# Relation layer edge loop: scores and weights in groups of four steps, computed one group ahead of use

A Trainium2 kernel in raw Bass, reviewed for correctness before it was run.

## The reference

~~~python
import numpy as np
import jax
import jax.numpy as jnp
def _softmax(x, axis=-1):
    return jax.nn.softmax(x, axis=axis)
def _gelu(x):
    return jax.nn.gelu(x, approximate=True)
def _silu(x):
    return jax.nn.silu(x)
def _sigmoid(x):
    return jax.nn.sigmoid(x)
def _layernorm(x, axis=-1, eps=1e-05):
    m = jnp.mean(x, axis=axis, keepdims=True)
    v = jnp.var(x, axis=axis, keepdims=True)
    return (x - m) / jnp.sqrt(v + eps)
def _scatter_add(tgt, idx, src, axis=0):
    return tgt.at[idx].add(src)
def _segment_sum(src, seg, n):
    return jax.ops.segment_sum(src, seg, n)
kernel_name = 'mk_gnn_resnorm_d2_gnn_r16_ec6294'
def setup_inputs(seed: int=0):
    np.random.seed(seed)
    _w = jnp.asarray
    def _rec_inputs():
        import jax
        import jax.numpy as jnp
        _gk = jax.random.key(seed)
        x = -8.776e-05 + 1 * jax.random.normal(jax.random.fold_in(_gk, 1), (6250, 256), jnp.float32)
        src = jax.random.randint(jax.random.fold_in(_gk, 2), (100000,), 0, 6250, jnp.int32)
        dst = jnp.minimum((6250 * jax.random.uniform(jax.random.fold_in(_gk, 3), (100000,)) ** 2.0).astype(jnp.int32), 99999)
        _o = jnp.argsort(dst, stable=True)
        src = src[_o]
        dst = dst[_o]
        edge_type_200 = jax.random.randint(jax.random.fold_in(_gk, 13), (100000,), 0, 200, jnp.int32)
        return (x, src, dst, edge_type_200)
    x, src, dst, edge_type_200 = _rec_inputs()
    def _L0_gnn_setup():
        import jax, jax.numpy as jnp
        import numpy as np
        N = 1250
        E = 20000
        D_IN = 256
        HID = 64
        HEADS = 4
        D_OUT = 256
        EPS = 1e-05
        SLOPE = 0.2
        def _gat(x, src, dst, W, a_src, a_dst, b, heads, ch, concat):
            n = x.shape[0]
            h = (x @ W).reshape(n, heads, ch)
            es = (h * a_src).sum(-1)
            ed = (h * a_dst).sum(-1)
            e = jax.nn.leaky_relu(es[src] + ed[dst], SLOPE)
            m = jax.ops.segment_max(e, dst, num_segments=n)
            w = jnp.exp(e - m[dst])
            den = jax.ops.segment_sum(w, dst, num_segments=n)
            alpha = w / den[dst]
            msg = h[src] * alpha[:, :, None]
            out = jax.ops.segment_sum(msg, dst, num_segments=n)
            out = out.reshape(n, heads * ch) if concat else out.mean(axis=1)
            return out + b
        def _layernorm(x, g, b):
            mu = x.mean(-1, keepdims=True)
            v = ((x - mu) ** 2).mean(-1, keepdims=True)
            return (x - mu) * jax.lax.rsqrt(v + EPS) * g + b
        key = jax.random.key(seed)
        ks = jax.random.split(key, 10)
        def glorot(k, shape):
            fan_in, fan_out = (shape[0], int(np.prod(shape[1:])))
            s = np.sqrt(2.0 / (fan_in + fan_out)).astype(np.float32)
            return jax.random.normal(k, shape, dtype=jnp.float32) * s
        x = jax.random.normal(ks[0], (N, D_IN), dtype=jnp.float32)
        edge_index = jax.random.randint(ks[1], (2, E), 0, N, dtype=jnp.int64)
        return {'x': x, 'edge_index': edge_index, 'W1': glorot(ks[2], (D_IN, HEADS * HID)), 'a1_src': glorot(ks[3], (HEADS, HID)), 'a1_dst': glorot(ks[4], (HEADS, HID)), 'b1': jnp.zeros((HEADS * HID,), jnp.float32), 'ln_g': jnp.ones((HEADS * HID,), jnp.float32), 'ln_b': jnp.zeros((HEADS * HID,), jnp.float32), 'W2': glorot(ks[5], (HEADS * HID, D_OUT)), 'a2_src': glorot(ks[6], (1, D_OUT)), 'a2_dst': glorot(ks[7], (1, D_OUT)), 'b2': jnp.zeros((D_OUT,), jnp.float32)}
    _L0_gnn_all = _L0_gnn_setup()
    _L0_gnn_in = {k: v for k, v in _L0_gnn_all.items() if k in ('W1', 'a1_src', 'a1_dst', 'b1', 'ln_g', 'ln_b', 'W2', 'a2_src', 'a2_dst', 'b2')}
    del _L0_gnn_all
    def _L1_gnn_setup():
        import jax, jax.numpy as jnp
        import numpy as np
        N, D, E, R = (3125, 256, 40000, 200)
        if __name__ == '__main__':
            out = reference(**setup_inputs())
            print(out.shape, out.dtype)
        key = jax.random.key(seed)
        ks = jax.random.split(key, 12)
        def xavier(k, shape, gain=np.sqrt(2.0)):
            fan_in, fan_out = (shape[0], shape[1])
            bound = gain * np.sqrt(6.0 / (fan_in + fan_out))
            return jax.random.uniform(k, shape, jnp.float32, -bound, bound)
        return {'h': jax.random.normal(ks[0], (N, D), jnp.float32), 'rel_emb': jax.random.normal(ks[1], (R, D), jnp.float32) * 0.1, 'weight_neighbor': xavier(ks[2], (D, D)), 'a': xavier(ks[3], (3 * D, 1)), 'W3': xavier(ks[4], (3 * D, 3 * D)), 'loop_weight': xavier(ks[5], (D, D)), 'evolve_loop_weight': xavier(ks[6], (D, D)), 'src': jax.random.randint(ks[7], (E,), 0, N, jnp.int32), 'dst': jax.random.randint(ks[8], (E,), 0, N, jnp.int32), 'etype': jax.random.randint(ks[9], (E,), 0, R, jnp.int32)}
    _L1_gnn_all = _L1_gnn_setup()
    _L1_gnn_in = {k: v for k, v in _L1_gnn_all.items() if k in ('rel_emb', 'weight_neighbor', 'a', 'W3', 'loop_weight', 'evolve_loop_weight')}
    del _L1_gnn_all
    return {'x': x, 'src': src, 'dst': dst, 'edge_type_200': edge_type_200, 'L0_gnn_W1': _L0_gnn_in['W1'], 'L0_gnn_a1_src': _L0_gnn_in['a1_src'], 'L0_gnn_a1_dst': _L0_gnn_in['a1_dst'], 'L0_gnn_b1': _L0_gnn_in['b1'], 'L0_gnn_ln_g': _L0_gnn_in['ln_g'], 'L0_gnn_ln_b': _L0_gnn_in['ln_b'], 'L0_gnn_W2': _L0_gnn_in['W2'], 'L0_gnn_a2_src': _L0_gnn_in['a2_src'], 'L0_gnn_a2_dst': _L0_gnn_in['a2_dst'], 'L0_gnn_b2': _L0_gnn_in['b2'], 'L1_gnn_rel_emb': _L1_gnn_in['rel_emb'], 'L1_gnn_weight_neighbor': _L1_gnn_in['weight_neighbor'], 'L1_gnn_a': _L1_gnn_in['a'], 'L1_gnn_W3': _L1_gnn_in['W3'], 'L1_gnn_loop_weight': _L1_gnn_in['loop_weight'], 'L1_gnn_evolve_loop_weight': _L1_gnn_in['evolve_loop_weight']}
def reference(x, src, dst, edge_type_200, L0_gnn_W1, L0_gnn_a1_src, L0_gnn_a1_dst, L0_gnn_b1, L0_gnn_ln_g, L0_gnn_ln_b, L0_gnn_W2, L0_gnn_a2_src, L0_gnn_a2_dst, L0_gnn_b2, L1_gnn_rel_emb, L1_gnn_weight_neighbor, L1_gnn_a, L1_gnn_W3, L1_gnn_loop_weight, L1_gnn_evolve_loop_weight):
    import jax
    import jax.numpy as jnp
    def _L0_gnn_ref(x, edge_index, W1, a1_src, a1_dst, b1, ln_g, ln_b, W2, a2_src, a2_dst, b2):
        import jax, jax.numpy as jnp
        import numpy as np
        N = 1250
        E = 20000
        D_IN = 256
        HID = 64
        HEADS = 4
        D_OUT = 256
        EPS = 1e-05
        SLOPE = 0.2
        def _gat(x, src, dst, W, a_src, a_dst, b, heads, ch, concat):
            n = x.shape[0]
            h = (x @ W).reshape(n, heads, ch)
            es = (h * a_src).sum(-1)
            ed = (h * a_dst).sum(-1)
            e = jax.nn.leaky_relu(es[src] + ed[dst], SLOPE)
            m = jax.ops.segment_max(e, dst, num_segments=n)
            w = jnp.exp(e - m[dst])
            den = jax.ops.segment_sum(w, dst, num_segments=n)
            alpha = w / den[dst]
            msg = h[src] * alpha[:, :, None]
            out = jax.ops.segment_sum(msg, dst, num_segments=n)
            out = out.reshape(n, heads * ch) if concat else out.mean(axis=1)
            return out + b
        def _layernorm(x, g, b):
            mu = x.mean(-1, keepdims=True)
            v = ((x - mu) ** 2).mean(-1, keepdims=True)
            return (x - mu) * jax.lax.rsqrt(v + EPS) * g + b
        loops = jnp.arange(N, dtype=edge_index.dtype)
        src = jnp.concatenate([edge_index[0], loops])
        dst = jnp.concatenate([edge_index[1], loops])
        h = _gat(x, src, dst, W1, a1_src, a1_dst, b1, HEADS, HID, True)
        h = jax.nn.relu(_layernorm(h, ln_g, ln_b))
        out = _gat(h, src, dst, W2, a2_src, a2_dst, b2, 1, D_OUT, False)
        return out
    def _L1_gnn_ref(h, rel_emb, weight_neighbor, a, W3, loop_weight, evolve_loop_weight, src, dst, etype):
        import jax, jax.numpy as jnp
        import numpy as np
        N, D, E, R = (3125, 256, 40000, 200)
        if __name__ == '__main__':
            out = reference(**setup_inputs())
            print(out.shape, out.dtype)
        n, d = h.shape
        e = src.shape[0]
        in_deg = jax.ops.segment_sum(jnp.ones((e,), h.dtype), dst, num_segments=n)
        loop_message = jnp.where((in_deg > 0)[:, None], h @ loop_weight, h @ evolve_loop_weight)
        W = (W3 @ a)[:, 0]
        w_src, w_dst, w_rel = (W[:d], W[d:2 * d], W[2 * d:])
        rel_e = rel_emb[etype]
        score = h[src] @ w_src + h[dst] @ w_dst + rel_e @ w_rel
        alpha = jnp.exp(jax.nn.leaky_relu(score))[:, None]
        alpha = alpha / jnp.sum(alpha, axis=1, keepdims=True)
        msg = (h[src] + rel_e) @ weight_neighbor * alpha
        agg = jax.ops.segment_sum(msg, dst, num_segments=n)
        node_repr = jax.nn.relu(agg) + loop_message
        return node_repr
    edge_index = jnp.stack([src, dst])
    x = _layernorm(x + _L0_gnn_ref(x, edge_index, L0_gnn_W1, L0_gnn_a1_src, L0_gnn_a1_dst, L0_gnn_b1, L0_gnn_ln_g, L0_gnn_ln_b, L0_gnn_W2, L0_gnn_a2_src, L0_gnn_a2_dst, L0_gnn_b2), axis=-1)
    x = _layernorm(x + _L1_gnn_ref(x, L1_gnn_rel_emb, L1_gnn_weight_neighbor, L1_gnn_a, L1_gnn_W3, L1_gnn_loop_weight, L1_gnn_evolve_loop_weight, src, dst, edge_type_200), axis=-1)
    return x
_drawn_inputs = setup_inputs
def setup_inputs(seed=0):
    import zlib
    import numpy as np
    out = dict(_drawn_inputs(seed))
    spreads = {'L0_gnn_b1': (0.0, 0.1),
     'L0_gnn_ln_g': (1.0, 0.2),
     'L0_gnn_ln_b': (0.0, 0.1),
     'L0_gnn_b2': (0.0, 0.1)}
    factors = {}
    for name, (base, spread) in spreads.items():
        noise = np.random.default_rng([zlib.crc32(name.encode()), seed]).standard_normal(out[name].shape)
        drawn = base * np.exp(spread * noise) if base else spread * noise
        out[name] = jnp.asarray(drawn.astype(out[name].dtype))
    for name, factor in factors.items():
        out[name] = (out[name] * factor).astype(out[name].dtype)
    return out
~~~

## The kernel before

This version passed the check below.

Parts that the change does not touch are left out, as marked.

~~~python
from contextlib import ExitStack
import concourse.bass as bass
from concourse import mybir
F32 = mybir.dt.float32
BF16 = mybir.dt.bfloat16
I32 = mybir.dt.int32
ALU = mybir.AluOpType
ACT = mybir.ActivationFunctionType
AX_X = mybir.AxisListType.X
P = 128
N, D, E = 6250, 256, 100000
NB = -(-N // P)
NFULL, NLAST = N // P, N % P
TILES = -(-E // P)
TPR = 7
RW = TPR * P
ROWS = -(-TILES // TPR)
EFULL, ELAST = E // RW, E % RW
U = 16
H = U // 2
TURNS = -(-(TILES + NB - 1) // U)
STEPS = TURNS * U
HALF = STEPS // 2
NCH = -(-STEPS // P)
SELF = 1250
SELFB = -(-SELF // P)
HEADS, HID = 4, 64
REL = 200
LC = 8
BIG = 1e30
PAD_DST = 8191
NODE_U = 7
NODE_TURNS = NB // NODE_U
EPS = 1e-5
assert HALF * 2 == STEPS and HALF <= 512
assert NODE_TURNS * NODE_U == NB and EFULL == ROWS - 1 and ROWS * TPR >= TILES
assert RW % (4 * LC) == 0 and STEPS % (4 * U) == 0
class Chain:
    def __init__(self, eng, sem, base=0):
        self.eng, self.sem, self.base, self.n = eng, sem, base, 0
    def __call__(self, ins):
        ins.then_inc(self.sem, 1)
        self.n += 1
        self.eng.wait_ge(self.sem, self.base + self.n)
def after(eng, sem, value):
    if not (isinstance(value, int) and value <= 0):
        eng.wait_ge(sem, value)
def settled(eng, passed):
    eng.sem_inc(passed, 1)
def blocks_of(k, engine, i):
    steps = k.block_of[0:1, i * U:(i + 1) * U] if isinstance(i, int) else k.block_of[0:1, bass.ds(i * U, U)]
    return k.nc.values_load_multi_w_load_instructions(
        steps, engines=[engine], min_val=0, max_val=NB - 1,
        skip_runtime_bounds_check_because="step s = tile + block, with 0 <= tile < TILES counted up to s")[1]
def turns(eng, n, body):
    body(0)
    with eng.Fori(1, n - 1) as i:
        body(i)
    body(n - 1)
def program(nc, a, out):
    with ExitStack() as top:
        k = Kernel(nc, a, out, top)
        edge_structure(k)
        first_projection(k)
        with ExitStack() as ctx:
            acc = gat_layer(k, ctx, HEADS, k.h1_d)
# ... lines 67 to 73 left out
class Kernel:
    def __init__(self, nc, a, out, ctx):
# ... lines 76 to 78 left out
        self.passed = ctx.enter_context(nc.semaphore("waits_passed"))
        sb = self.sb
        self.h1_d = nc.dram_tensor("h1_rows", (NB * P, D), F32, kind="Internal").ap()
        self.h2_d = nc.dram_tensor("h2_rows", (NB * P, D), F32, kind="Internal").ap()
        self.x1_d = nc.dram_tensor("x1_rows", (NB * P, D + 1), F32, kind="Internal").ap()
        self.dlo_d = nc.dram_tensor("dst_local_by_step", (NCH * P, P), BF16, kind="Internal").ap()
        self.elo_d = nc.dram_tensor("relation_by_step", (NCH * P, P), BF16, kind="Internal").ap()
        self.slo_d = nc.dram_tensor("src_low_by_column", (RW, ROWS), BF16, kind="Internal").ap()
# ... lines 87 to 102 left out
    def sb(self, ctx, name, shape, dt=F32):
        return ctx.enter_context(self.nc.sbuf_tensor(self.fresh(name), shape, dt))
    def psum(self, ctx, name, shape, dt=F32):
        return ctx.enter_context(self.nc.psum_tensor(self.fresh(name), shape, dt))
    def sem(self, name):
        self.sems.append(self.nc.alloc_semaphore(name=self.fresh(name)))
# ... lines 109 to 117 left out
def edge_structure(k):
    k.phase()
    nc, sb, sem = k.nc, k.sb, k.sem
    with ExitStack() as ctx:
# ... lines 122 to 142 left out
        s_dve, s_ge, s_one = sem("dve"), sem("begun"), sem("ones")
        s_cnt, s_sel, s_exp, s_evac = sem("counted"), sem("steptile"), sem("expanded"), sem("evacuated")
        s_dst = sem("dst_local")
        s_dstf, s_low, s_tp, s_tc, s_lowd = sem("dst_step"), sem("low"), sem("turned"), sem("turned_out"), sem("low_out")
        names = ("src", "dst", "et")
        with nc.Block() as block:
# ... lines 149 to 183 left out
            def _(dve):
# ... lines 185 to 213 left out
                link(nc.vector.tensor_scalar(tile_of[:, :].rearrange("p (a s) -> p a s", a=2), pair[0][:, :, 0:HALF],
                                             -1.0, 0.0, ALU.add, ALU.max))
                link(nc.vector.tensor_tensor(block_f[:, :], k.iota_row[:, 0:STEPS], tile_of[:, :], ALU.subtract))
                link(nc.vector.tensor_scalar(k.block_of[:, :], block_f[0:1, :], NB - 1.0, None, ALU.min))
                for g in range(TPR):
                    nc.vector.tensor_scalar(k.steptile[:, g, :], tile_of[0:ROWS, :], k.tile_no[0:ROWS, g:g + 1], None,
                                            ALU.is_equal).then_inc(s_sel, 1)
                dve.wait_ge(s_exp, 1)
                nc.vector.scalar_tensor_tensor(
                    out=k.dst_step[:, :].rearrange("p (a s) -> p a s", a=2),
# ... lines 224 to 226 left out
            def _(pe):
                pe.wait_ge(s_one, 2)
                for g in range(TPR):
                    pe.wait_ge(s_ge, g + 1)
                    for h in range(2):
                        last = nc.tensor.matmul(pair[0][:, h, 0:HALF], ones[:, :],
                                                begun[:, g, h * HALF:(h + 1) * HALF],
                                                start=(g == 0), stop=(g == TPR - 1))
                last.then_inc(s_cnt, 1)
                pe.wait_ge(s_low, 1)
                for g in range(TPR):
# ... lines 238 to 243 left out
                for q, x in enumerate((flt["dst"], flt["src"], flt["et"], first_f)):
                    if q == 3:
                        pe.wait_ge(s_dst, 1)
                    for g in range(TPR):
                        for h in range(2):
                            last = nc.tensor.matmul(pair[(q + 1) % 3][:, h, 0:HALF], x[:, g * P:(g + 1) * P],
                                                    k.steptile[:, g, h * HALF:(h + 1) * HALF],
                                                    start=(g == 0), stop=(g == TPR - 1))
                    last.then_inc(s_exp, 1)
                pe.wait_ge(s_evac, 2)
                for m, x in enumerate((k.dst_step, k.et_step)):
# ... lines 255 to 260 left out
            def _(act):
# ... lines 262 to 264 left out
                for q, y in enumerate((None, k.src_step, k.et_step, k.first_step)):
                    if y is None:
                        continue
                    act.wait_ge(s_exp, q + 1)
                    nc.scalar.activation(y[:, :].rearrange("p (a s) -> p a s", a=2),
                                         pair[(q + 1) % 3][:, :, 0:HALF], ACT.Copy).then_inc(s_evac, 1)
# ... lines 271 to 276 left out
def pe_project(k, pe, xin, slots, s_x, tps, s_tp, s_xt, xt, w, ops, s_mm, s_out, chunks, per=1):
    nc = k.nc
    def body(i):
        def turn_block(u):
# ... lines 281 to 283 left out
            for c, (lo, wd) in enumerate(chunks):
                last = nc.tensor.transpose(tps[u % 2][0:wd, c, :], xin[:, u % slots, lo:lo + wd], k.ident[:, :])
            last.then_inc(s_tp, 1)
        def multiply(u):
            n = i * NODE_U + u
            pe.wait_ge(s_xt, n + 1)
            after(pe, s_out, per * (n - 1 if u else n))
            for group in w:
                o, cs = group
                for m, (c, wt) in enumerate(cs):
                    wd = chunks[c][1]
                    last = nc.tensor.matmul(ops[u % 2][:, o:o + wt.shape[-1]], xt[u % 2][0:wd, c, :], wt,
                                            start=(m == 0), stop=(m == len(cs) - 1))
            last.then_inc(s_mm, 1)
        for u in range(NODE_U):
            turn_block(u)
# ... lines 300 to 303 left out
def rows_of(dram, n):
    return dram[bass.ds(n * P, P), :] if not isinstance(n, int) else dram[n * P:(n + 1) * P, :]
def first_projection(k):
    k.phase()
    nc, sb, sem = k.nc, k.sb, k.sem
    W = D + 2 * HEADS
    with ExitStack() as ctx:
# ... lines 311 to 322 left out
        with nc.Block() as block:
            @block.sync
            def _(sp):
# ... lines 326 to 328 left out
                def body(i):
                    for u in range(NODE_U):
                        n = i * NODE_U + u
                        after(sp, s_tp, n - NODE_U + 1)
                        if isinstance(n, int) and n == NB - 1:
                            sp.wait_ge(s_last, 1)
                            sp.dma_start(xin[0:NLAST, u, :], k.a["x"][n * P:N, :]).then_inc(s_x[u], 16)
# ... lines 336 to 339 left out
            def _(dve):
# ... lines 341 to 351 left out
                def body(i):
                    for u in range(NODE_U):
                        n = i * NODE_U + u
                        if isinstance(n, int) and n == NB - NODE_U:
                            dve.wait_ge(s_tp, NB - NODE_U)
                            nc.vector.memset(xin[:, NODE_U - 1, :], 0.0).then_inc(s_last, 1)
# ... lines 358 to 388 left out
def lookup_src(k, C, node, out_row):
    k.phase()
    nc, sb, sem = k.nc, k.sb, k.sem
    NQ = 4
    NL = RW // LC // NQ
    with ExitStack() as ctx:
# ... lines 395 to 404 left out
        with nc.Block() as block:
# ... lines 406 to 415 left out
            def _(dve):
# ... lines 417 to 419 left out
                def one_hot(i, q):
# ... lines 421 to 423 left out
                    nc.vector.tensor_scalar(hot[q][:, :], low[q][:, :], k.iota_part[:, 0:1], None,
                                            ALU.is_equal).then_inc(s_hot, 1)
                    after(dve, s_prod, n - 1)
                    hi = k.src_hi[:, n * LC:(n + 1) * LC] if isinstance(n, int) else k.src_hi[:, bass.ds(n * LC, LC)]
# ... lines 428 to 450 left out
            def _(pe):
                pe.wait_ge(s_tab, 1)
                def body(i):
                    for q in range(NQ):
                        n = NQ * i + q
                        pe.wait_ge(s_hot, n + 1)
                        after(pe, s_prod, n - 1)
                        for j in range(LC):
                            for m in range(3):
                                last = nc.tensor.matmul(ps[q % 2][0:ROWS, j, 0:C * NB],
                                                        hot[q][:, j * ROWS:(j + 1) * ROWS],
                                                        tab[:, m, :, :].rearrange("p c b -> p (c b)"),
                                                        start=(m == 0), stop=(m == 2))
                        last.then_inc(s_mm, 1)
                turns(pe, NL, body)
def lookup_dst(k, C, node, out_step, rel=None):
    k.phase()
    nc, sb, sem = k.nc, k.sb, k.sem
    NQ = 4
    NL = STEPS // U // NQ
    kinds = 1 if rel is None else 3
    with ExitStack() as ctx:
# ... lines 473 to 482 left out
        with nc.Block() as block:
# ... lines 484 to 495 left out
            def _(dve):
# ... lines 497 to 503 left out
                def one_hot(i, q):
# ... lines 505 to 507 left out
                    for m, (x, p) in enumerate(((0, k.iota_part), (1, k.iota_part), (1, part2))[0:kinds]):
                        nc.vector.tensor_scalar(hot[q % 2][:, m, :], low[q][:, x, :], p[:, 0:1], None,
                                                ALU.is_equal).then_inc(s_hot, 1)
                def total(n, h):
                    dve.wait_ge(s_mm, n + 1)
# ... lines 513 to 523 left out
            def _(pe):
                pe.wait_ge(s_tab, 1)
                def body(i):
                    for q in range(NQ):
                        n = NQ * i + q
                        blocks = blocks_of(k, mybir.EngineType.PE, n)
                        pe.wait_ge(s_hot, (n + 1) * kinds)
                        after(pe, s_red, n - 1)
                        for u in range(U):
# ... lines 533 to 537 left out
                            for m in range(1, kinds):
                                last = nc.tensor.matmul(o, hots[:, m, :], rtab[:, m - 1, :], start=False,
                                                        stop=(m == kinds - 1))
                        last.then_inc(s_mm, 1)
                turns(pe, NL, body)
def segment_max(k, C, es, most):
    k.phase()
    nc, sb, sem = k.nc, k.sb, k.sem
    with ExitStack() as ctx:
# ... lines 547 to 555 left out
        with nc.Block() as block:
            @block.vector
            def _(dve):
# ... lines 559 to 562 left out
                for d in range(2):
# ... lines 564 to 576 left out
                    nc.vector.tensor_tensor_scan(o[:, way], on_t[:, 1, way], on_t[:, 0, way], -BIG,
                                                 ALU.add, ALU.max).then_inc(s_run, 1)
                    dve.wait_ge(s_cp, d + 1)
                    link(nc.vector.tensor_copy(carry[:, d, :], tps[2][0:ROWS, 0:C]))
# ... lines 581 to 593 left out
def expand(k, rows_steps):
    k.phase()
    nc, sem = k.nc, k.sem
    with ExitStack() as ctx:
        ps = [k.psum(ctx, f"pair{i}", [P, 2, 512]) for i in range(2)]
        s_mm, s_ev = sem("expanded"), sem("expanded_read")
        with nc.Block() as block:
            @block.tensor
            def _(pe):
                for q, (row, _) in enumerate(rows_steps):
                    after(pe, s_ev, q - 1)
                    for g in range(TPR):
                        for h in range(2):
                            last = nc.tensor.matmul(ps[q % 2][:, h, 0:HALF], row[:, g * P:(g + 1) * P],
                                                    k.steptile[:, g, h * HALF:(h + 1) * HALF],
                                                    start=(g == 0), stop=(g == TPR - 1))
                    last.then_inc(s_mm, 1)
            @block.scalar
            def _(act):
# ... lines 613 to 616 left out
def gat_layer(k, ctx, C, rows_d):
    W = D + 2 * C
# ... lines 619 to 635 left out
def edge_weights(k, C, both, ed, wx):
    k.phase()
    nc, sem = k.nc, k.sem
    with ExitStack() as ctx:
# ... lines 640 to 642 left out
        with nc.Block() as block:
# ... lines 644 to 655 left out
            def _(act):
                act.wait_ge(s_u, 1)
                for c in range(C):
                    nc.scalar.activation(wx[:, :, c], leaky[:, c, :], ACT.Exp).then_inc(s_w, 1)
def indices(k, act, idx, s_idx, s_row, i, h):
    for u in range(h * H, (h + 1) * H):
        after(act, s_row[u], 16 * i)
    s = i * U + h * H
    settled(act, k.passed)
    k.nc.scalar.activation(idx[:, h * H:(h + 1) * H],
                           k.src_step[:, s:s + H] if isinstance(s, int) else k.src_step[:, bass.ds(s, H)],
                           ACT.Copy).then_inc(s_idx, 1)
def hand_indices(k, act, idx, s_idx, s_row, i, u):
    if u == 0:
        indices(k, act, idx, s_idx, s_row, i, 1)
    if u == H and not (isinstance(i, int) and i == TURNS - 1):
        indices(k, act, idx, s_idx, s_row, i + 1, 0)
def row_steps(k, C, rows_d, acc, wx):
    k.phase()
    nc, sb, sem = k.nc, k.sb, k.sem
    W = D + 2 * C
    with ExitStack() as ctx:
# ... lines 678 to 686 left out
        with nc.Block() as block:
            @block.gpsimd
            def _(pool):
                def body(i):
                    for u in range(U):
                        n = i * U + u
                        if u % H == 0:
                            pool.wait_ge(s_idx, 2 * i + u // H + 1)
                        after(pool, s_wt, n - U + 1)
                        settled(pool, k.passed)
                        pool.indirect_dma_start(
                            out=rows[:, u, :], out_offset=None, in_=rows_d,
                            in_offset=bass.IndirectOffsetOnAxis(ap=idx[:, u:u + 1], axis=0)).then_inc(s_row[u], 16)
                turns(pool, TURNS, body)
            @block.scalar
            def _(act):
                indices(k, act, idx, s_idx, s_row, 0, 0)
                def body(i):
                    for u in range(U):
# ... lines 706 to 711 left out
                        if C == 1:
                            act.wait_ge(s_row[u], 16 * (i + 1))
                            settled(act, k.passed)
                            nc.scalar.activation(weighed[:, u, 0:D], rows[:, u, :], ACT.Copy,
# ... lines 716 to 718 left out
            def _(dve):
                nc.vector.memset(acc[:, :, :], 0.0).then_inc(s_zero, 1)
                dve.wait_ge(s_zero, 1)
                def body(i):
                    blocks = blocks_of(k, mybir.EngineType.DVE, i)
                    def prepare(u):
                        n = i * U + u
                        after(dve, s_mm, n - U + 1)
                        d = k.dst_step[:, n:n + 1] if isinstance(n, int) else k.dst_step[:, bass.ds(n, 1)]
                        nc.vector.tensor_scalar(hot[:, u, :], k.iota_row[:, 0:P], d, None, ALU.is_equal).then_inc(s_hot, 1)
                        if C > 1:
                            dve.wait_ge(s_row[u], 16 * (i + 1))
                            w = wx[:, n:n + 1, 0:C] if isinstance(n, int) else wx[:, bass.ds(n, 1), 0:C]
                            nc.vector.tensor_tensor(
                                weighed[:, u, 0:D].rearrange("p (c e) -> p c e", c=C),
                                rows[:, u, :].rearrange("p (c e) -> p c e", c=C),
                                w.rearrange("p o c -> p c o").to_broadcast([P, C, D // C]), ALU.mult).then_inc(s_wt, 1)
                    def add(u):
# ... lines 737 to 739 left out
                        after(dve, s_acc, n)
                        o = acc[:, bass.ds(b, 1), :].rearrange("p o w -> p (o w)")
                        nc.vector.tensor_tensor(o, o, ps[u % 2][:, 0:W],
                                                ALU.add).then_inc(s_acc, 1)
# ... lines 744 to 748 left out
                    add(U - 1)
                turns(dve, TURNS, body)
            @block.tensor
            def _(pe):
                def body(i):
                    for u in range(U):
                        n = i * U + u
                        pe.wait_ge(s_hot, n + 1)
                        pe.wait_ge(s_wt, n + 1)
                        pe.wait_ge(s_wc, n + 1)
                        after(pe, s_acc, n - 1)
                        nc.tensor.matmul(ps[u % 2][:, 0:W], hot[:, u, :], weighed[:, u, :],
                                         start=True, stop=True).then_inc(s_mm, 1)
                turns(pe, TURNS, body)
def softmax_end(k, C, acc, h_d):
    k.phase()
    nc, sb, sem = k.nc, k.sb, k.sem
    with ExitStack() as ctx:
# ... lines 767 to 771 left out
        s_dve, s_h, s_x, s_f = sem("dve"), sem("h_in"), sem("exponents"), sem("factors")
        first = slice(0, SELFB)
        with nc.Block() as block:
            @block.sync
# ... lines 776 to 778 left out
            def _(dve):
# ... lines 780 to 786 left out
                link(v.tensor_tensor(e[:, :, :], k.node_s[:, 0:C, first], k.node_s[:, HEADS:HEADS + C, first], ALU.add))
                link(v.scalar_tensor_tensor(out=e[:, :, :], in0=e[:, :, :], scalar=0.2, in1=e[:, :, :], op0=ALU.mult, op1=ALU.max))
                for c in range(C):
                    link(v.scalar_tensor_tensor(out=e[:, c, :], in0=other[:, :], scalar=-BIG, in1=e[:, c, :],
                                                op0=ALU.mult, op1=ALU.add))
                link(v.tensor_scalar(z[:, :, :], den[:, :, first], 0.0, -BIG, ALU.is_equal, ALU.mult))
                link(v.tensor_tensor(m[:, :, :], top, z[:, :, :], ALU.add))
                link(v.tensor_tensor(z[:, :, :], m[:, :, :], e[:, :, :], ALU.max))
                link(v.tensor_tensor(m[:, :, :], m[:, :, :], z[:, :, :], ALU.subtract))
                v.tensor_tensor(e[:, :, :], e[:, :, :], z[:, :, :], ALU.subtract).then_inc(s_x, 1)
# ... lines 797 to 801 left out
                link(v.tensor_tensor(coef[:, :, first], coef[:, :, first], fs[:, :, :], ALU.add))
                link(v.tensor_scalar(coef[:, :, :], coef[:, :, :], 1e-30, None, ALU.max))
                link(v.reciprocal(coef[:, :, :], coef[:, :, :]))
                link(v.tensor_tensor(fs[:, :, :], fs[:, :, :], coef[:, :, first], ALU.mult))
                link(v.tensor_tensor(coef[:, :, first], coef[:, :, first], fe[:, :, :], ALU.mult))
                dve.wait_ge(s_h, 16)
                for c in range(C):
                    o = slice(c * D // C, (c + 1) * D // C)
                    link(v.tensor_tensor(acc[:, :, o], acc[:, :, o], coef[:, c, :].unsqueeze(2).to_broadcast([P, NB, D // C]), ALU.mult))
                    link(v.tensor_tensor(hs[:, :, o], hs[:, :, o], fs[:, c, :].unsqueeze(2).to_broadcast([P, SELFB, D // C]), ALU.mult))
                link(v.tensor_tensor(acc[:, first, 0:D], acc[:, first, 0:D], hs[:, :, :], ALU.add))
            @block.scalar
            def _(act):
                act.wait_ge(s_x, 1)
                act.wait_ge(s_dve, 3 + 2 + C + 4)
                nc.scalar.activation(fe[:, :, :], m[:, :, :], ACT.Exp).then_inc(s_f, 1)
                nc.scalar.activation(fs[:, :, :], e[:, :, :], ACT.Exp).then_inc(s_f, 1)
def norm_factors(k, dve, link, x, stats, mean, rstd, s_var, s_root):
    v = k.nc.vector
# ... lines 821 to 832 left out
    dve.wait_ge(s_root, 1)
    link(v.reciprocal(rstd, rstd))
def at(x, n):
    return x[:, n, :] if isinstance(n, int) else x[:, bass.ds(n, 1), :].rearrange("p o d -> p (o d)")
def col(x, n):
    return x[:, n:n + 1] if isinstance(n, int) else x[:, bass.ds(n, 1)]
def gat_epilogue_1(k, acc):
    nc, sb, sem = k.nc, k.sb, k.sem
    softmax_end(k, HEADS, acc, k.h1_d)
    k.phase()
    W = D + 2
    with ExitStack() as ctx:
# ... lines 845 to 860 left out
        with nc.Block() as block:
# ... lines 862 to 906 left out
            def _(act):
                act.wait_ge(s_var, NB + 1)
                nc.scalar.activation(rstd[:, :], rstd[:, :], ACT.Sqrt).then_inc(s_root, 1)
                def body(i):
# ... lines 911 to 915 left out
                    def store(u):
# ... lines 917 to 919 left out
                        nc.scalar.activation(hout[:, u, :], ops[u % 2][:, 0:D], ACT.Copy).then_inc(s_ev, 1)
                        o = k.node_s[:, 0:2 * HEADS:HEADS, n:n + 1] if isinstance(n, int) else k.node_s[:, 0:2 * HEADS:HEADS, bass.ds(n, 1)]
                        nc.scalar.activation(o, ops[u % 2][:, D:W].rearrange("p (c o) -> p c o", o=1), ACT.Copy).then_inc(s_out, 1)
                        act.wait_ge(s_ev, n + 1)
# ... lines 924 to 935 left out
def gat_epilogue_2(k, acc):
# ... lines 937 to 939 left out
    with ExitStack() as ctx:
# ... lines 941 to 960 left out
        with nc.Block() as block:
# ... lines 962 to 1008 left out
                turns(dve, NODE_TURNS, body)
            @block.tensor
            def _(pe):
                pe.wait_ge(s_wb, 3)
                for q in range(2):
                    last = nc.tensor.matmul(wps[:, q, :], wb[:, q, :], k.ident[:, :], start=True, stop=True)
                last.then_inc(s_wp, 1)
                pe_project(k, pe, xin, NODE_U, lambda e, i, u: e.wait_ge(s_x, i * NODE_U + u + 1), tps, s_tp, s_xt, xt,
                           [(0, [(c, w[:, c, :]) for c in range(2)])], ops, s_mm, s_out, [(0, P), (P, P)])
            @block.scalar
            def _(act):
                act.wait_ge(s_var, NB + 1)
                nc.scalar.activation(rstd[:, :], rstd[:, :], ACT.Sqrt).then_inc(s_root, 1)
                def body(i):
                    for u in range(NODE_U):
                        n = i * NODE_U + u
                        act.wait_ge(s_mm, n + 1)
                        after(act, s_st[u], 16 * i)
                        settled(act, k.passed)
                        nc.scalar.activation(xin[:, u, D:D + 1], ops[u % 2][:, 0:1], ACT.Copy).then_inc(s_sc, 1)
                        nc.scalar.activation(col(k.node_s[:, HEADS, :], n), ops[u % 2][:, 1:2], ACT.Copy).then_inc(s_out, 1)
                        act.wait_ge(s_sc, n + 1)
                        act.wait_ge(s_x, n + 1)
                        act.dma_start(rows_of(k.x1_d, n), xin[:, u, :]).then_inc(s_st[u], 16)
                turns(act, NODE_TURNS, body)
                for u in range(NODE_U):
                    act.wait_ge(s_st[u], 16 * NODE_TURNS)
ONE_HOT = D + 1
ONES = ONE_HOT + REL
RW_COLS = ONES + 1
def relation_layer(k, ctx):
    acc = k.sb(ctx, "acc", [P, NB, RW_COLS])
    with ExitStack() as inner:
        ed = k.sb(inner, "ed_step", [P, STEPS, 1])
        lookup_dst(k, 1, k.node_s[:, HEADS:HEADS + 1, :], ed, rel=k.srel[:, :])
        relation_steps(k, acc, ed[:, :, 0])
    return acc
def relation_steps(k, acc, rest_of_score):
    k.phase()
    nc, sb, sem = k.nc, k.sb, k.sem
    W = RW_COLS
    with ExitStack() as ctx:
        rows = sb(ctx, "rows", [P, U, W])
        hot = sb(ctx, "hot", [P, U, P])
        idx = sb(ctx, "idx", [P, U], I32)
        part = sb(ctx, "score", [P, 2, H])
        inv = sb(ctx, "inverse", [P, 2, H])
        alpha = sb(ctx, "alpha", [P, 2, H])
        away = sb(ctx, "distance", [P, 2, REL])
        ps = [k.psum(ctx, f"sum{i}", [P, 512]) for i in range(2)]
        s_idx = sem("indices")
        s_row = [sem(f"row_in{u}") for u in range(U)]
        s_hot, s_rel, s_mm, s_acc, s_zero = sem("hot"), sem("relation_hot"), sem("summed"), sem("added"), sem("zeroed")
        s_sum, s_score, s_exp, s_inv, s_alpha, s_away = (sem("score_sum"), sem("score"), sem("exp"), sem("inverse"),
                                                         sem("alpha"), sem("distance"))
        with nc.Block() as block:
            @block.gpsimd
            def _(pool):
                def body(i):
                    for u in range(U):
                        n = i * U + u
                        if u % H == 0:
                            pool.wait_ge(s_idx, 2 * i + u // H + 1)
                        after(pool, s_mm, n - U + 1)
                        settled(pool, k.passed)
                        pool.indirect_dma_start(
                            out=rows[:, u, 0:D + 1], out_offset=None, in_=k.x1_d,
                            in_offset=bass.IndirectOffsetOnAxis(ap=idx[:, u:u + 1], axis=0)).then_inc(s_row[u], 16)
                turns(pool, TURNS, body)
            @block.scalar
            def _(act):
                indices(k, act, idx, s_idx, s_row, 0, 0)
                def body(i):
                    for u in range(U):
                        n = i * U + u
                        hand_indices(k, act, idx, s_idx, s_row, i, u)
                        if u % H == 0:
                            act.wait_ge(s_score, 2 * i + u // H + 1)
                            nc.scalar.activation(part[:, u // H, 0:H], part[:, u // H, 0:H], ACT.Exp).then_inc(s_exp, 1)
                        after(act, s_mm, n - U + 1)
                        settled(act, k.passed)
                        nc.scalar.activation(away[:, u % 2, :], k.iota_row[:, 0:REL], ACT.Abs, scale=-1.0,
                                             bias=col(k.et_step, n)).then_inc(s_away, 1)
                        act.wait_ge(s_away, n + 1)
                        nc.scalar.activation(rows[:, u, ONE_HOT:ONES], away[:, u % 2, :], ACT.Relu, scale=-1.0,
                                             bias=1.0).then_inc(s_rel, 1)
                turns(act, TURNS, body)
            @block.vector
            def _(dve):
                nc.vector.memset(acc[:, :, :], 0.0).then_inc(s_zero, 1)
                nc.vector.memset(rows[:, :, ONES:W], 1.0).then_inc(s_zero, 1)
                dve.wait_ge(s_zero, 2)
                def body(i):
                    blocks = blocks_of(k, mybir.EngineType.DVE, i)
                    def score(h):
                        t, s, us = 2 * i + h, i * U + h * H, slice(h * H, (h + 1) * H)
                        for u in range(h * H, (h + 1) * H):
                            dve.wait_ge(s_row[u], 16 * (i + 1))
                        r = rest_of_score[:, s:s + H] if isinstance(s, int) else rest_of_score[:, bass.ds(s, H)]
                        nc.vector.tensor_tensor(part[:, h, :], rows[:, us, D], r, ALU.add).then_inc(s_sum, 1)
                        dve.wait_ge(s_sum, t + 1)
                        nc.vector.scalar_tensor_tensor(out=part[:, h, :], in0=part[:, h, :], scalar=0.01,
                                                       in1=part[:, h, :], op0=ALU.mult, op1=ALU.max).then_inc(s_score, 1)
                    def weights(h):
                        t = 2 * i + h
                        dve.wait_ge(s_exp, t + 1)
                        nc.vector.reciprocal(inv[:, h, :], part[:, h, :]).then_inc(s_inv, 1)
                        dve.wait_ge(s_inv, t + 1)
                        after(dve, s_mm, t * H)
                        nc.vector.tensor_tensor(alpha[:, h, :], part[:, h, :], inv[:, h, :], ALU.mult).then_inc(s_alpha, 1)
                        dve.wait_ge(s_alpha, t + 1)
                    def prepare(u):
                        n = i * U + u
                        if u % H == 0:
                            weights(u // H)
                        after(dve, s_mm, n - U + 1)
                        nc.vector.tensor_scalar(hot[:, u, :], k.iota_row[:, 0:P], col(k.dst_step, n),
                                                alpha[:, u // H, u % H:u % H + 1],
                                                ALU.is_equal, ALU.mult).then_inc(s_hot, 1)
                    def add(u):
                        n = i * U + u
                        b = blocks[u]
                        dve.wait_ge(s_mm, n + 1)
                        after(dve, s_acc, n)
                        o = at(acc, b)
                        nc.vector.tensor_tensor(o, o, ps[u % 2][:, 0:W], ALU.add).then_inc(s_acc, 1)
                    for u in range(U):
                        if u % H == 0:
                            score(u // H)
                        prepare(u)
                        if u >= 2:
                            add(u - 2)
                    add(U - 2)
                    add(U - 1)
                turns(dve, TURNS, body)
            @block.tensor
            def _(pe):
                pe.wait_ge(s_zero, 2)
                def body(i):
                    for u in range(U):
                        n = i * U + u
                        pe.wait_ge(s_row[u], 16 * (i + 1))
                        pe.wait_ge(s_hot, n + 1)
                        pe.wait_ge(s_rel, n + 1)
                        after(pe, s_acc, n - 1)
                        nc.tensor.matmul(ps[u % 2][:, 0:W], hot[:, u, :], rows[:, u, :],
                                         start=True, stop=True).then_inc(s_mm, 1)
                turns(pe, TURNS, body)
def relation_epilogue(k, acc):
    k.phase()
    nc, sb, sem = k.nc, k.sb, k.sem
    X1 = ONES
    WX = X1 + D
    chunks = [(0, P), (P, P), (ONE_HOT, P), (ONE_HOT + P, REL - P), (X1, P), (X1 + P, P)]
    with ExitStack() as ctx:
        x = sb(ctx, "x1_all", [P, NB, D])
        wn = sb(ctx, "w_neighbour", [P, 2, D])
        wr = sb(ctx, "rel_times_wn", [P, 2, D])
        wl = sb(ctx, "loop_weights", [P, 2, 2 * D])
        some = sb(ctx, "has_edges", [P, NB])
        stats, mean, rstd = sb(ctx, "stats", [P, NB, 6]), sb(ctx, "mean", [P, NB]), sb(ctx, "rstd", [P, NB])
        s_in, s_dve, s_var, s_root = sem("in"), sem("dve"), sem("statistics"), sem("root")
        with ExitStack() as c2:
            rel = sb(c2, "rel_rows", [P, 2, D])
            relt = sb(c2, "rel_turned", [P, 2, 2 * P])
            rps = k.psum(c2, "rel_ps", [P, 2, 2, P])
            wps = [k.psum(c2, f"wr_ps{i}", [P, 512]) for i in range(2)]
            s_zero, s_rt, s_rc, s_wr = sem("zeroed"), sem("rel_turned"), sem("rel_copied"), sem("rel_product")
            with nc.Block() as block:
                @block.gpsimd
                def _(pool):
                    nc.gpsimd.memset(rel[:, :, :], 0.0).then_inc(s_zero, 1)
                @block.sync
                def _(sp):
                    sp.dma_start(x[:, :, :], k.x1_d[:, 0:D].rearrange("(b p) d -> p b d", p=P)).then_inc(s_in, 16)
                    sp.dma_start(wn[:, :, :], k.a["L1_gnn_weight_neighbor"].rearrange("(c p) n -> p c n", p=P)).then_inc(s_in, 16)
                    for m, n in enumerate(("L1_gnn_loop_weight", "L1_gnn_evolve_loop_weight")):
                        sp.dma_start(wl[:, :, m * D:(m + 1) * D], k.a[n].rearrange("(c p) n -> p c n", p=P)).then_inc(s_in, 16)
# ... lines 1187 to 1191 left out
                def _(pe):
                    pe.wait_ge(s_in, 96)
                    for r in range(2):
                        for c in range(2):
                            last = nc.tensor.transpose(rps[:, c, r, :], rel[:, r, c * P:(c + 1) * P], k.ident[:, :])
                    last.then_inc(s_rt, 1)
                    pe.wait_ge(s_rc, 1)
                    for r in range(2):
                        for c in range(2):
                            last = nc.tensor.matmul(wps[r][:, 0:D], relt[:, c, r * P:(r + 1) * P], wn[:, c, :],
                                                    start=(c == 0), stop=(c == 1))
                    last.then_inc(s_wr, 1)
                @block.vector
                def _(dve):
# ... lines 1206 to 1212 left out
        with ExitStack() as c2:
# ... lines 1214 to 1218 left out
            with ExitStack() as c3:
                tps = [k.psum(c3, f"tps{i}", [P, 8, P]) for i in range(2)]
                ops = [k.psum(c3, f"ops{i}", [P, 1024]) for i in range(2)]
                with nc.Block() as block:
# ... lines 1223 to 1250 left out
                    def _(dve):
                        v = nc.vector
                        def body(i):
                            def copy(u):
# ... lines 1255 to 1257 left out
                                for lo, hi, p in ((0, 3, P), (3, 4, REL - P), (4, 6, P)):
                                    last = v.tensor_copy(xt[u % 2][0:p, lo:hi, :], tps[u % 2][0:p, lo:hi, :])
                                    if lo < 4:
                                        last.then_inc(s_lp, 1)
                                last.then_inc(s_xt, 1)
                            def join(u):
                                n = i * NODE_U + u
# ... lines 1265 to 1304 left out
_INS = ["x", "src", "dst", "edge_type_200", "L0_gnn_W1", "L0_gnn_a1_src", "L0_gnn_a1_dst", "L0_gnn_b1", "L0_gnn_ln_g",
        "L0_gnn_ln_b", "L0_gnn_W2", "L0_gnn_a2_src", "L0_gnn_a2_dst", "L0_gnn_b2", "L1_gnn_rel_emb",
        "L1_gnn_weight_neighbor", "L1_gnn_a", "L1_gnn_W3", "L1_gnn_loop_weight", "L1_gnn_evolve_loop_weight"]
def kernel(**inputs):
# ... lines 1309 to 1314 left out
    for name in _INS:
        a = _np.ascontiguousarray(inputs[name])
        arrays[f"in_{name}_dram"] = a
        args[name] = nc.dram_tensor(f"in_{name}_dram", a.shape, _mybir.dt.from_np(a.dtype), kind="ExternalInput").ap()
    out = nc.dram_tensor("out_0_dram", (N, D), _mybir.dt.float32, kind="ExternalOutput").ap()
# ... lines 1320 to 1323 left out
~~~

## The change

In `relation_steps` the edge score, its exponential and the normalised weight were computed for eight steps at once, at the moment the first of them was needed, so VectorE and ScalarE waited on each other twice a turn. The change splits each sixteen-step turn into four groups of `QS = 4` and computes group t+1 while group t is consumed, carrying group 0 of the next turn over the turn boundary. Gather indices are also handed out earlier, at steps 4 and 12, so that the rows of the next group have arrived when its score is formed. `alpha`, `inv` and `part` become four-slot rings, and the reuse of `alpha` is guarded by `s_hot` instead of `s_mm`.

~~~diff
--- before.py
+++ after.py
@@ -17,8 +17,9 @@
 ROWS = -(-TILES // TPR)
 EFULL, ELAST = E // RW, E % RW
 U = 16
 H = U // 2
+QS = U // 4
 TURNS = -(-(TILES + NB - 1) // U)
 STEPS = TURNS * U
 HALF = STEPS // 2
 NCH = -(-STEPS // P)
@@ -1050,11 +1051,11 @@
     with ExitStack() as ctx:
         rows = sb(ctx, "rows", [P, U, W])
         hot = sb(ctx, "hot", [P, U, P])
         idx = sb(ctx, "idx", [P, U], I32)
-        part = sb(ctx, "score", [P, 2, H])
-        inv = sb(ctx, "inverse", [P, 2, H])
-        alpha = sb(ctx, "alpha", [P, 2, H])
+        part = sb(ctx, "score", [P, 4, QS])
+        inv = sb(ctx, "inverse", [P, 4, QS])
+        alpha = sb(ctx, "alpha", [P, 4, QS])
         away = sb(ctx, "distance", [P, 2, REL])
         ps = [k.psum(ctx, f"sum{i}", [P, 512]) for i in range(2)]
         s_idx = sem("indices")
         s_row = [sem(f"row_in{u}") for u in range(U)]
@@ -1076,16 +1077,24 @@
                             in_offset=bass.IndirectOffsetOnAxis(ap=idx[:, u:u + 1], axis=0)).then_inc(s_row[u], 16)
                 turns(pool, TURNS, body)
             @block.scalar
             def _(act):
+                def exp(i, g):
+                    act.wait_ge(s_score, 4 * i + g + 1)
+                    nc.scalar.activation(part[:, g, :], part[:, g, :], ACT.Exp).then_inc(s_exp, 1)
                 indices(k, act, idx, s_idx, s_row, 0, 0)
+                indices(k, act, idx, s_idx, s_row, 0, 1)
+                exp(0, 0)
                 def body(i):
                     for u in range(U):
                         n = i * U + u
-                        hand_indices(k, act, idx, s_idx, s_row, i, u)
-                        if u % H == 0:
-                            act.wait_ge(s_score, 2 * i + u // H + 1)
-                            nc.scalar.activation(part[:, u // H, 0:H], part[:, u // H, 0:H], ACT.Exp).then_inc(s_exp, 1)
+                        last = isinstance(i, int) and i == TURNS - 1
+                        if u % H == QS and not last:
+                            indices(k, act, idx, s_idx, s_row, i + 1, u // H)
+                        if u % QS == 0 and u + QS < U:
+                            exp(i, u // QS + 1)
+                        elif u % QS == 0 and not last:
+                            exp(i + 1, 0)
                         after(act, s_mm, n - U + 1)
                         settled(act, k.passed)
                         nc.scalar.activation(away[:, u % 2, :], k.iota_row[:, 0:REL], ACT.Abs, scale=-1.0,
                                              bias=col(k.et_step, n)).then_inc(s_away, 1)
@@ -1097,34 +1106,34 @@
             def _(dve):
                 nc.vector.memset(acc[:, :, :], 0.0).then_inc(s_zero, 1)
                 nc.vector.memset(rows[:, :, ONES:W], 1.0).then_inc(s_zero, 1)
                 dve.wait_ge(s_zero, 2)
+                def score(i, g):
+                    t, s, us = 4 * i + g, i * U + g * QS, slice(g * QS, (g + 1) * QS)
+                    for u in range(g * QS, (g + 1) * QS):
+                        dve.wait_ge(s_row[u], 16 * (i + 1))
+                    r = rest_of_score[:, s:s + QS] if isinstance(s, int) else rest_of_score[:, bass.ds(s, QS)]
+                    nc.vector.tensor_tensor(part[:, g, :], rows[:, us, D], r, ALU.add).then_inc(s_sum, 1)
+                    dve.wait_ge(s_sum, t + 1)
+                    nc.vector.scalar_tensor_tensor(out=part[:, g, :], in0=part[:, g, :], scalar=0.01,
+                                                   in1=part[:, g, :], op0=ALU.mult, op1=ALU.max).then_inc(s_score, 1)
+                def weights(i, g):
+                    t = 4 * i + g
+                    dve.wait_ge(s_exp, t + 1)
+                    nc.vector.reciprocal(inv[:, g, :], part[:, g, :]).then_inc(s_inv, 1)
+                    dve.wait_ge(s_inv, t + 1)
+                    after(dve, s_hot, (t - 3) * QS)
+                    nc.vector.tensor_tensor(alpha[:, g, :], part[:, g, :], inv[:, g, :], ALU.mult).then_inc(s_alpha, 1)
+                    dve.wait_ge(s_alpha, t + 1)
+                score(0, 0)
+                weights(0, 0)
                 def body(i):
                     blocks = blocks_of(k, mybir.EngineType.DVE, i)
-                    def score(h):
-                        t, s, us = 2 * i + h, i * U + h * H, slice(h * H, (h + 1) * H)
-                        for u in range(h * H, (h + 1) * H):
-                            dve.wait_ge(s_row[u], 16 * (i + 1))
-                        r = rest_of_score[:, s:s + H] if isinstance(s, int) else rest_of_score[:, bass.ds(s, H)]
-                        nc.vector.tensor_tensor(part[:, h, :], rows[:, us, D], r, ALU.add).then_inc(s_sum, 1)
-                        dve.wait_ge(s_sum, t + 1)
-                        nc.vector.scalar_tensor_tensor(out=part[:, h, :], in0=part[:, h, :], scalar=0.01,
-                                                       in1=part[:, h, :], op0=ALU.mult, op1=ALU.max).then_inc(s_score, 1)
-                    def weights(h):
-                        t = 2 * i + h
-                        dve.wait_ge(s_exp, t + 1)
-                        nc.vector.reciprocal(inv[:, h, :], part[:, h, :]).then_inc(s_inv, 1)
-                        dve.wait_ge(s_inv, t + 1)
-                        after(dve, s_mm, t * H)
-                        nc.vector.tensor_tensor(alpha[:, h, :], part[:, h, :], inv[:, h, :], ALU.mult).then_inc(s_alpha, 1)
-                        dve.wait_ge(s_alpha, t + 1)
                     def prepare(u):
                         n = i * U + u
-                        if u % H == 0:
-                            weights(u // H)
                         after(dve, s_mm, n - U + 1)
                         nc.vector.tensor_scalar(hot[:, u, :], k.iota_row[:, 0:P], col(k.dst_step, n),
-                                                alpha[:, u // H, u % H:u % H + 1],
+                                                alpha[:, u // QS, u % QS:u % QS + 1],
                                                 ALU.is_equal, ALU.mult).then_inc(s_hot, 1)
                     def add(u):
                         n = i * U + u
                         b = blocks[u]
@@ -1132,13 +1141,17 @@
                         after(dve, s_acc, n)
                         o = at(acc, b)
                         nc.vector.tensor_tensor(o, o, ps[u % 2][:, 0:W], ALU.add).then_inc(s_acc, 1)
                     for u in range(U):
-                        if u % H == 0:
-                            score(u // H)
+                        ahead = (i, u // QS + 1) if u + QS < U else (i + 1, 0)
+                        more = u + QS < U or not (isinstance(i, int) and i == TURNS - 1)
+                        if u % QS == 0 and more:
+                            score(*ahead)
                         prepare(u)
                         if u >= 2:
                             add(u - 2)
+                        if u % QS == QS - 1 and more:
+                            weights(*ahead)
                     add(U - 2)
                     add(U - 1)
                 turns(dve, TURNS, body)
             @block.tensor
~~~

## The check

The check is the build for the chip, then a run in the instruction-level simulator with its race detector on. The run must end, and the outputs must be finite and agree with the reference within bounds. The ways it can end:

A. it passes
B. a data race: two accesses to the same memory (SBUF, PSUM or DRAM) that nothing orders, a PSUM bank conflict among them
C. a semaphore race: a wait that different increments can meet, or an increment or clear that is not ordered with a wait and can change what the wait sees
D. deadlock or hang: instructions wait on each other for ever, whether the build finds the cycle, the simulator stops, or the run times out
E. NaN or inf turns up in an output or on the way
F. wrong values: finite, but they differ from the reference by more than the check allows
G. a read of memory that was never written or still holds another tile's data, or an access out of bounds
H. the build refuses the kernel: no space, an operand or instruction that the hardware rules do not allow, or a check of the builder such as low-precision accumulation
I. the chip stops the program with an error

## The review, before the run

Constants: `TURNS` = 52, `STEPS` = 832, `U` = 16, `QS` = 4. Group number is t = 4i+g.

**Deadlock over the new lookahead (riskiest).** DVE at turn i, u=12 runs `score(i+1, 0)`, which needs gathers 16(i+1)+0..3.
- Pool needs `s_idx` ≥ 2(i+1)+1. ACT supplies it at u=4 of turn i.
- Pool needs `s_mm` ≥ 16i+4 at most. DVE has already passed `add(9)` of turn i, so `s_mm` ≥ 16i+10.
- ACT at u=12 waits on `s_row[8..15]` ≥ 16(i+1). Those gathers need `s_mm` ≤ 16i and the index half written at u=12 of the previous turn.
- ACT then runs `exp(i+1, 0)`, which waits for that DVE score. DVE reaches it with `s_rel` only up to 16i+10, already given by ACT at u=9.
- The same check at u=0, 4 and 8 closes. DVE needs `s_rel` 16i, 16i+2 and 16i+6, all issued before ACT blocks.
- Startup: `score(0,0)` needs four gathers, `exp(0,0)` follows in ACT's prologue, then `weights(0,0)`. No cycle.

**Counts.** Scores, exps and weights each run (0,0), then (i,1), (i,2), (i,3), (i+1,0) per turn. Each engine uses that one order, so t+1 matches `s_sum`, `s_score`, `s_exp`, `s_inv` and `s_alpha`. In turn 51 `more` and `last` suppress the fifth, giving 208 everywhere. `s_idx` goes (0,0), (0,1), then (i+1,0), (i+1,1), matching `2 * i + u // H + 1`, 104 in total.

**`alpha` reuse.** `weights(t)` overwrites the slot of group t-4, last read by the `hot` of step 4(t-4)+3. `after(dve, s_hot, (t - 3) * QS)` waits for exactly that increment. DVE has already issued 4t of them, so it cannot wait on its own future. The reader of `alpha` follows `dve.wait_ge(s_alpha, t + 1)`. This matters because the Trainium skill's VectorE page says the pipeline drain does not make a same-engine read-after-write safe.

**`part` and `inv` reuse.** A slot is rewritten four groups later. DVE has by then waited on `s_exp`, `s_inv` and `s_alpha` for its last use. The in-place Exp sits between `s_score` and `s_exp`.

**`rows`.** A gather into slot u waits for `s_mm` of step n-16. That matmul follows the earlier score read through `s_hot`. The score waits for all four `s_row` at their full multiple of 16. ACT's Relu writes columns 257..456, disjoint from the gather's 0..256. Relu for group g also follows `score(i, g)`, because ACT has already passed `exp(i, g+1)`. In the final group `exp(51,3)` gives that order.

**`idx` and semaphore ordering.** `indices(i+1, h)` waits for all eight `s_row` of that half in turn i, so the gathers have finished with the old indices. The next gather into those slots waits on the resulting `s_idx`. No two gathers share a semaphore in flight.

**`hot`, PSUM, `acc`.** These are unchanged. The matmul waits `s_acc` ≥ n-1 for its bank, and `add` waits `s_mm` ≥ n+1.

**Shapes and bounds.** `rows[:, us, D]`, the `rest_of_score` slice and `part[:, g, :]` are all [128, 4]. `alpha[:, u // QS, u % QS]` picks slot g*4+j, which matches. The largest lookahead score slice in the loop is 816..820, and the largest index slice is 51*16+8+8 = 832. Both are in range. The loop has i ≥ 1, so (t-3)*4 ≥ 8.

**Numerics.** The arithmetic per edge is the same; only the grouping differs. SBUF size is unchanged.

**Least trust.** The turn boundary, `score(i + 1, 0)` with a runtime i, deserves the least trust: it adds a few register-held wait values on DVE beside sixteen loaded block numbers. The old code already used `i + 1` through `hand_indices`, so the expression form is proven. Only register pressure is open, and it grows by a handful.

Chances: A 90%, B 3%, C 2%, D 2%, E 0.5%, F 1%, G 0.5%, H 1%, I 0%.

Forecast: A

## The result

The version passed the check.

## Which parts matter

Each of these was run through the same check:

- the change without its part at lines 1084 to 1087 (from `hand_indices(k, act, idx, s_idx, s_row, i, u)`) of the kernel before: was refused by the build ("IndexError: slice (Some(0), Some(8), None) for dimension 2 is out of range [0, 4] for [128, 4, 4] /   line 1079, in relation_steps: @block.scalar /   line 1101, in _: turns(act, TURNS, body)")

## Why

The change deepens the chain from index to gather, score, exponential and weight, so the first question is whether any engine waits for something that lies behind its own wait.

**Turn boundary.**
- In VectorE's code for u = 12, `score(*ahead)` with `ahead` = (i+1, 0) comes before `prepare(12)`. It waits on `s_row[0..3]` at 16(i+2).
- Those gathers wait for `s_idx` ≥ 2(i+1)+1 and for `s_mm` of at most 16i+4.
- ScalarE gives that index increment at u = 4 through `indices(k, act, idx, s_idx, s_row, i + 1, u // H)`. This stands before `exp(i + 1, 0)` at its u = 12.
- VectorE's `add(9)` precedes u = 12, so `s_mm` is already at least 16i+10. The one-hot rows this needed came from ScalarE's u = 9 and earlier, also before that exponential.

The chain therefore ends in work that stands ahead of these waits in each engine's code. If `indices(i+1, 0)` and `indices(i+1, 1)` were both moved behind `exp(i + 1, 0)`, ScalarE would wait for VectorE's score, VectorE for the gather, and GPSIMD for an index increment behind ScalarE's wait. This is not run.

**Index halves.** The prologue hands out (0, 0) and (0, 1). Each turn then hands out (i+1, 0) and (i+1, 1), so increment 2i+h+1 always stands for half h of turn i. That is what `pool.wait_ge(s_idx, 2 * i + u // H + 1)` expects. Without the second prologue call, the increment for (1, 0) would be counted as half 1 of turn 0, and the gather would read unwritten `idx` columns (not run).

**Group counts.** Both engines follow the order (0,0), then (i,1), (i,2), (i,3), (i+1,0). That is 1 + 51·4 + 3 = 208 groups. The guards `more` on VectorE and `last` on ScalarE drop the same group in turn 51. With only one of the guards, the unguarded engine would slice past the 832 columns in the last turn, `rest_of_score[:, 832:836]` on VectorE or `k.src_step[:, 832:840]` on ScalarE, which the build would probably refuse. If that were let through, VectorE would wait for rows that are never gathered, or ScalarE for a score that is never formed (not run).

**`alpha` slots.** `weights` for group t overwrites the slot of group t−4, whose last reader is the `hot` of step 4(t−4)+3. `after(dve, s_hot, (t - 3) * QS)` asks for exactly that increment. At that point VectorE has issued 4t of them, so it does not wait for its own future. `dve.wait_ge(s_alpha, t + 1)` orders the write before the next `hot`. The other two rings are rewritten only after `s_exp`, `s_inv` and `s_alpha` of their last use were waited for.

**`rows`.** A gather into slot u waits for the matmul sixteen steps earlier. That matmul waited for `s_hot`, which follows the score that read column D. The gather writes columns 0 to 256 and the Relu writes 257 to 456, so these two do not meet.

**The run with a part left out.** Restoring the old index and exponential lines was refused by the build. `part[:, u // H, 0:H]` asks for eight columns of a [128, 4, 4] tensor. This shows that ScalarE's exponential must change together with the ring shapes. It shows nothing about the lookahead or the index timing, because the build stops first.

The pass covers the whole of the changed code. It does not show which waits are necessary, nor whether the layer became faster.

## On a chip

No timing is shown, so whether the lookahead hides any latency on a chip is open. The gathers are issued from GPSIMD, and the Trainium skill's page on SBUF says VectorE can lock GPSIMD out of the shared port while it builds descriptors. By the semaphores in the code, that would delay a group but should not change its values.

## The review in hindsight

The review was right, and the deciding step was the turn-boundary trace. It put numbers on both sides: `score(i+1, 0)` needs `s_mm` of at most 16i+4 while `add(9)` has already ensured 16i+10. It also named ScalarE's u = 4 as the source of the index increment. The same counting closed the prologue, the last turn and the `s_hot` guard on `alpha`.

Two small points are loose. It says of `hot` that it is "unchanged", although its `alpha` operand now picks a slot of a four-slot ring; the review covers that operand elsewhere. It also says that the old code "already used `i + 1` through `hand_indices`, so the expression form is proven". That use was on ScalarE, while the doubt concerned VectorE with its sixteen loaded block numbers. The review left register pressure open, and the build settled it.

It did not single out that the ring shapes and ScalarE's slices must change together. The run with the old lines shows that this half-applied change stops at the build.

## What to carry to other kernels

When work is moved one group ahead across a loop boundary, list for each engine what stands in code before its new wait, and check that no increment the wait needs, directly or through another engine, comes from work behind that wait. Count prologue, steady turns and last turn on each engine separately, since the guards that drop the final group must agree. When a ring is reshaped, change every slice of it on every engine: here the old eight-wide slice on the four-wide tensor was refused by the build.
